# A change to a kernel

A Trainium2 kernel in raw Bass. Each change is traced through the code before it is run; then its result is given, and at the end why.

## The inputs

From the reference program:

~~~python
kernel_name = 'mk_seq_preln_d1_jaxref_r4_9157f5'
~~~

The reference program's inputs, by name, type and shape:

~~~text
L0_attn_hidden_states: float32 [2, 1024, 512]
L0_attn_residual: float32 [2, 512, 512]
L0_attn_W_in: float32 [512, 2368]
L0_attn_conv_w: float32 [1280, 4]
L0_attn_conv_b: float32 [1280]
L0_attn_A_log: float32 [64]
L0_attn_D: float32 [64]
L0_attn_dt_bias: float32 [64]
L0_attn_norm_w: float32 [1024]
L0_attn_W_out: float32 [1024, 512]
L0_attn_mup_vector: float32 [2368]
L0_ffn_gate_w: float32 [1408, 512]
L0_ffn_up_w: float32 [1408, 512]
L0_ffn_down_w: float32 [512, 1408]
L0_ffn_gate_s: float32 [1408]
L0_ffn_up_s: float32 [1408]
L0_ffn_down_s: float32 [512]
~~~

## The kernel

This version passes the check below. Parts that the changes do not touch are left out, as marked.

~~~python
import concourse.bass as bass
from concourse import mybir
from contextlib import ExitStack
import numpy as np
F32 = mybir.dt.float32
F32R = mybir.dt.float32r
I32 = mybir.dt.int32
I16 = mybir.dt.int16
ACT = mybir.ActivationFunctionType
ALU = mybir.AluOpType
P = 128
BATCH, LEN, HID = 2, 1024, 512
D_SSM, STATE, HEADS, TAPS = 1024, 128, 64, 4
HEAD = D_SSM // HEADS
INTER = 1408
EPS = 1e-5
BLOCKS = LEN // P
TOK = BATCH * P
KT = HID // P
ZT = D_SSM // P
CT = ZT + 2
PT = ZT + CT + 1
COLS = PT * P
Q = 64
STEPS = P // Q
GROUPS = 4
GH = HEADS // GROUPS
RING = GROUPS
# ... lines 29 to 32 left out
AHEAD = 1
LOGN = 12
FOLDS = (ZT // 2, ZT // 4, ZT // 8)
C_MUP, C_CW, C_CB, C_D, C_NW, C_DTB, C_ALOG = 0, PT, PT + 4 * CT, PT + 5 * CT, PT + 5 * CT + ZT, PT + 5 * CT + 2 * ZT, PT + 5 * CT + 2 * ZT + 1
C_N = C_ALOG + 1
MT = INTER // P
# ... lines 39 to 60 stand in the diff
        with ExitStack() as place:
            self.cin = sb(place, "cin", [P, CT, STEPS * BATCH, Q + TAPS - 1])
        self.xn_hi = sb(ctx, "x1n_hi", [P, KT, BT], F32R)
        sb(ctx, "past_cin", [P, CT * STEPS * BATCH * (Q + TAPS - 1) - KT * BT])
        with ExitStack() as place:
# ... lines 66 to 75 stand in the diff
        self.x_in, self.scales_in = sem("x1_in"), sem("scales_in")
# ... lines 77 to 93 stand in the diff
        def sem(name):
# ... lines 95 to 110 stand in the diff
        xin = sb("xin", [P, BATCH, HID])
        xres = hand.res
# ... lines 113 to 126 left out
        def pb(name, banks=1):
            return ctx.enter_context(nc.psum_tensor(name, [P, 512 * banks], F32))
        ps_proj = [pb("ps_proj0"), pb("ps_proj1")]
        ps_tok, ps_out = pb("ps_tok"), pb("ps_out")
        ps_x, ps_y = pb("ps_x", 2), pb("ps_y", 2)
# ... lines 132 to 137 left out
        zeroed, filled = sem("zeroed"), sem("filled")
# ... lines 139 to 141 left out
        cum_out, whole_out, whole_in = sem("cum_out"), sem("whole_out"), sem("whole_in")
        x1_out = hand.x1_out
        stats_made, stats_seen, moments_made, eps_added, rstd_made = (
            sem("stats_made"), sem("stats_seen"), sem("moments_made"), sem("eps_added"), sem("rstd_made"))
        xn_made, xn_turned, xn_hi_made, xn_split = sem("xn_made"), sem("xn_turned"), sem("xn_hi_made"), sem("xn_split")
# ... lines 147 to 154 left out
        xpad_made, xw_made, carry_made, carry_scaled, carry_added = (
            sem("xpad_made"), sem("xw_made"), sem("carry_made"), sem("carry_scaled"), sem("carry_added"))
        diffed, clamped, faded, mixed, ring_free = sem("diffed"), sem("clamped"), sem("faded"), sem("mixed"), sem("ring_free")
        update_made, state_faded, state_made = sem("update_made"), sem("state_faded"), sem("state_made")
        skip_made, y_made, gate_made, g_hi_made, g_split, squared, sq_folded = (
# ... lines 160 to 166 stand in the diff
        w_in_t = w_in.rearrange("(k p) n -> p k n", p=P)
        w_out_t = w_out.rearrange("(k p) n -> p k n", p=P)
# ... lines 169 to 185 left out
        def piece(n):
            if n < EVENTS:
                tiles = event_tiles(n)
                cols = slice(tiles[0] * P, (tiles[-1] + 1) * P)
# ... lines 190 to 198 left out
        def col(at):
            return consts[:, at:at + 1]
        def half(b):
# ... lines 202 to 207 stand in the diff
            sp.dma_start(xin[:], x_by_block[0]).then_inc(x_in, 16)
            sp.dma_start(consts[:], packed).then_inc(consts_in, 16)
            for n in range(PIECES):
                raw = piece(n)[2]
# ... lines 212 to 215 left out
                elif n < EVENTS:
                    at = event_tiles(n)[0] * P
# ... lines 218 to 221 left out
            def store_cum(i):
                sp.wait_ge(cum_made, i + 1)
                for j in range(STEPS):
                    sp.dma_start(cum_dram[bass.ds(i, 1), j, :, :].rearrange("a r t -> (a r) t"),
                                 dts[:, CUM, half(j)]).then_inc(cum_out, 16)
            def store_whole(i):
                sp.wait_ge(step_decayed, i + 1)
                sp.dma_start(whole_dram[bass.ds(i, 1), :, :].rearrange("a r j -> r (a j)"), step_decay[:]).then_inc(whole_out, 16)
            def load_whole(i, first):
                sp.wait_ge(whole_out, 16 * i + 16)
                if not first:
                    sp.wait_ge(state_faded, STEPS * i - 1)
                sp.dma_start(whole[:].rearrange("p r j -> p (r j)"),
                             whole_dram[bass.ds(i, 1), :, :].rearrange("a r j -> a (r j)").to_broadcast([P, BATCH * HEADS * STEPS])).then_inc(whole_in, 16)
            def load_cums(i, j, g, opening=False):
                if not opening:
                    sp.wait_ge(ring_free, GROUPS * (STEPS * i + j - 1) + g + 1)
                for b in range(BATCH):
                    src = cum_dram[bass.ds(i, 1), j, b * HEADS + g * GH:b * HEADS + (g + 1) * GH, :].rearrange("a h t -> a (h t)")
                    sp.dma_start(ring[half(b), g, :, :].rearrange(flat),
                                 src.to_broadcast([Q, GH * Q])).then_inc(ring_in[g], 16)
            def load_res(i, j, first):
                if first:
                    sp.wait_ge(lo_made, PIECES)
                else:
                    sp.wait_ge(x1_out[j], 32 * i)
                for b in range(BATCH):
                    sp.dma_start(xres[half(b), j, :],
                                 x_by_step[bass.ds(STEPS * i + j, 1), b, :, :].rearrange("a t h -> (a t) h")).then_inc(xres_in[j], 16)
            def store_x1(i, j):
                sp.wait_ge(x1_made, STEPS * i + j + 1)
                for b in range(BATCH):
                    sp.dma_start(x1_by_step[STEPS * i + j, b, :, :], xres[half(b), j, :]).then_inc(x1_out[j], 16)
# ... lines 255 to 280 stand in the diff
            sp.wait_ge(lo_made, LANDED_RING)
            sp.wait_ge(cum_out, 32)
            for g in range(GROUPS):
                load_cums(0, 0, g, opening=True)
            load_whole(0, True)
            body(0, True, False)
            for i in range(1, BLOCKS - 1):
                body(i, False, False)
# ... lines 289 to 306 stand in the diff
            pool.memset(chain[:], 1.0).then_inc(zeroed, 1)
            pool.memset(cin[:, :, 0:BATCH, 0:TAPS - 1], 0.0).then_inc(zeroed, 1)
            pool.memset(ones[:], 1.0).then_inc(zeroed, 1)
            pool.memset(eps[:], EPS).then_inc(zeroed, 1)
            pool.memset(hand.minus_half[:], -0.5).then_inc(hand.zeroed, 1)
            pool.memset(hand.eps[:], EPS).then_inc(hand.zeroed, 1)
            pool.wait_ge(zeroed, 7)
            pool.affine_select(out=eye[:], in_=eye[:], compare_op=ALU.not_equal, fill=1.0, base=0,
                               pattern=[[-1, P]], channel_multiplier=1).then_inc(filled, 1)
# ... lines 316 to 391 left out
            pool.wait_ge(hand.zeroed, 2)
            pool.wait_ge(hand.moments_made, TT)
            pool.tensor_tensor(hand.spread[:], hand.moments[:, :, 1], hand.eps[:], ALU.add).then_inc(hand.eps_added, 1)
            pool.wait_ge(hand.eps_added, 1)
# ... lines 396 to 401 stand in the diff
            act.activation(neg_a[:], col(C_ALOG), ACT.Exp).then_inc(a_made, 1)
            def weight_hi(n):
                act.wait_ge(raw_in[n], 32 if n == 0 else 16)
                hi, lo, raw = piece(n)
# ... lines 406 to 499 left out
            def square(c):
                act.wait_ge(g_split, c + 1)
                act.wait_ge(ss_made, c)
                if c == 0:
                    act.wait_ge(lo_made, LANDED_SQ)
                act.activation(sq[:].rearrange("p m (b t) -> p m b t", b=BATCH), ps_y_by_tile, ACT.Square).then_inc(squared, 1)
            def mean_square(c, j):
# ... lines 507 to 516 stand in the diff
                    evacuate(i, 6)
# ... lines 518 to 616 left out
            for i in range(1, BLOCKS - 1):
# ... lines 618 to 633 stand in the diff
                dve.wait_ge(hi_made, n + 1)
                hi, lo, raw = piece(n)
                if n < EVENTS:
                    dve.tensor_tensor(lo, raw, hi, ALU.subtract).then_inc(lo_made, 1)
# ... lines 638 to 742 left out
            def gate_lo(c):
                dve.wait_ge(g_hi_made, c + 1)
                dve.tensor_tensor(g_lo[:].rearrange("p m (b t) -> p m b t", b=BATCH), ps_y_by_tile,
                                  g_hi[:].rearrange("p m (b t) -> p m b t", b=BATCH), ALU.subtract).then_inc(g_split, 1)
            def make_x1(c):
                i, j = divmod(c, STEPS)
                dve.wait_ge(out_made, c + 1)
                dve.wait_ge(rs_made, c + 1)
                dve.wait_ge(xres_in[j], 32 * i + 32)
                dve.scalar_tensor_tensor(xres[:, j, :], ps_out[:], rs[:, j:j + 1], xres[:, j, :],
                                         ALU.mult, ALU.add).then_inc(x1_made, 1)
            def body(i, first, last):
# ... lines 755 to 760 stand in the diff
                    weight_lo(9)
                else:
                    make_x1(c - 2)
# ... lines 764 to 780 left out
                if first:
                    for n in range(EVENTS + 2, PIECES):
# ... lines 783 to 803 stand in the diff
                mask_cb(c)
                make_xpad(i, 1)
                if not first:
                    make_x1(c - 2)
# ... lines 808 to 821 left out
                conv_taps(i + 1, CONV_ORDER[8:10])
# ... lines 823 to 843 stand in the diff
                    dve.bn_stats(hand.stats[:, t, :], hand.xin[:, t, :]).then_inc(hand.stats_made, 1)
                dve.wait_ge(hand.stats_made, TT)
                dve.sem_inc(hand.stats_seen, 1)
                for t in range(TT):
                    dve.bn_aggr(hand.moments[:, t, :], hand.stats[:, t, :]).then_inc(hand.moments_made, 1)
            def mlp_normalise():
                dve.wait_ge(hand.rstd_made, 1)
                for t in range(TT):
                    dve.tensor_scalar(hand.xin[:, t, :], hand.xin[:, t, :], hand.moments[:, t, 0:1], hand.rstd[:, t:t + 1],
                                      ALU.subtract, ALU.mult).then_inc(hand.xn_made, 1)
            def mlp_norm_lo(t):
# ... lines 855 to 860 stand in the diff
            weight_lo(1)
# ... lines 862 to 880 left out
            dve.wait_ge(zeroed, 8)
            body(0, True, False)
# ... lines 883 to 897 stand in the diff
                pe.wait_ge(xn_made, 2 * j + b + 1)
                if not opening:
                    pe.wait_ge(evacuated, EVENTS * j - 1 + b)
                for k in range(KT):
                    made = pe.transpose(ps_proj[b][:, k * P:(k + 1) * P], xin[:, b, k * P:(k + 1) * P], eye[:])
                made.then_inc(xn_turned, 1)
            def project(j, e, halves=(0, 1)):
                tiles = event_tiles(e)
                for h in halves[:len(tiles)]:
# ... lines 907 to 912 left out
                    cols = slice(m * P, (m + 1) * P)
# ... lines 914 to 967 left out
            def group(c, g):
                pe.wait_ge(mixed, GROUPS * c + g + 1)
                for q in range(2):
                    for n in range(GH // 8):
                        for pair in range(4):
                            h = 8 * n + 2 * pair + q
                            for b in range(BATCH):
                                at = b * 512 + (2 * g + n) * Q
                                made = pe.matmul(ps_y[32 * pair:32 * pair + 32, at:at + Q], xpad[half(b), g * GH + h, :],
                                                 ring[half(b), g, h, :], start=(c == g == n == q == 0), stop=(q == 1), skip_group_check=True)
                made.then_inc(ring_free, 1)
# ... lines 979 to 1000 left out
            def sum_squares(c):
                pe.wait_ge(sq_folded, len(FOLDS) * (c + 1))
                pe.wait_ge(mixed, min(GROUPS * (c + 2), GROUPS * STEPS * BLOCKS))
                if c % STEPS == 1 and c < STEPS * BLOCKS - 1:
                    pe.wait_ge(tokd_kept, c + 3)
                pe.matmul(ps_ss, sq[:, 0, :], ones[:], start=True, stop=True).then_inc(ss_made, 1)
            FIRST_HALF, SECOND_HALF = range(0, ZT // 2), range(ZT // 2, ZT)
            def body(i, first, last):
# ... lines 1009 to 1043 left out
                    project(i + 1, 2)
                carry(i, 1)
# ... lines 1046 to 1051 stand in the diff
                group(c, 1)
                if not last:
# ... lines 1054 to 1092 left out
            project_out(c, FIRST_HALF)
            mlp_turn(2)
# ... lines 1095 to 1135 stand in the diff
                sp.sem_inc(free, AHEAD)
            for j in range(STEPS):
                sp.wait_ge(x1_out[j], 32 * BLOCKS)
            sp.wait_ge(turned, TT)
            load_x(1)
            def body(j, first, last):
                for t in range(TT):
# ... lines 1143 to 1145 left out
                    sp.wait_ge(stored[t % 2], AHEAD + 16 * (2 * j + t // 2))
                    sp.dma_start(res[:, t % 2, :], x_by_block[bass.ds(j, 1), :, t, :].rearrange("a p h -> (a p) h")).then_inc(res_in[t % 2], 16)
                    if t >= 1:
                        store(j, t - 1)
                store(j, TT - 1)
# ... lines 1151 to 1171 stand in the diff
                pool.wait_ge(eps_added, j + 1)
                pool.tensor_tensor(rstd[:], spread[:], minus_half[:], ALU.pow).then_inc(rstd_made, 1)
            def body(j, first, last):
                if not (first or last):
                    norm_scale(j + 1)
                for t in range(TT):
# ... lines 1178 to 1202 stand in the diff
                    act.wait_ge(gu_made, n + 1)
                    if m >= 2:
# ... lines 1205 to 1227 stand in the diff
                    dve.bn_stats(stats[:, t, :], xin[:, t, :]).then_inc(stats_made, 1)
                dve.wait_ge(stats_made, TT * j + TT)
                dve.sem_inc(stats_seen, 1)
                for t in range(TT):
                    dve.bn_aggr(moments[:, t, :], stats[:, t, :]).then_inc(moments_made, 1)
            def normalise(j):
                dve.wait_ge(rstd_made, j + 1)
                for t in range(TT):
                    dve.tensor_scalar(xin[:, t, :], xin[:, t, :], moments[:, t, 0:1], rstd[:, t:t + 1],
# ... lines 1237 to 1276 stand in the diff
                        norm(j + 1)
                    if m == 5 and not last:
                        normalise(j + 1)
                dve.wait_ge(h_split, MT * j + MT)
                scale_down(j, 0)
                scale_down(j, 1)
                if not last:
                    for t in range(TT):
# ... lines 1285 to 1298 stand in the diff
                    pe.wait_ge(split, TT * j + t - 1)
                for k in range(KT):
                    made = pe.transpose(ps_t[t % 2][:, k * P:(k + 1) * P], xin[:, t, k * P:(k + 1) * P], eye[:])
                made.then_inc(turned, 1)
# ... lines 1303 to 1309 stand in the diff
                if t >= 2:
                    pe.wait_ge(down_scaled, AHEAD + TT * j + t - 1)
                else:
                    pe.wait_ge(down_scaled, AHEAD + TT * j)
                for m in range(MT):
# ... lines 1315 to 1324 stand in the diff
                    if m >= 2:
# ... lines 1326 to 1335 stand in the diff
                down(j, 1, exact)
                if not last:
                    for t in range(TT):
                        turn(j + 1, t)
# ... lines 1340 to 1363 stand in the diff
    a = {name: np.ascontiguousarray(v) for name, v in inputs.items()}
    A, M = "L0_attn_", "L0_ffn_"
    def by_tile(v, width=P):
# ... lines 1367 to 1370 left out
    mixer_consts = np.concatenate([
# ... lines 1372 to 1375 left out
    mlp_scales = np.concatenate([by_tile(a[M + "gate_s"]), by_tile(a[M + "up_s"])], axis=1)
    arrays = {
# ... lines 1378 to 1381 left out
    arrays = {name: np.ascontiguousarray(v) for name, v in arrays.items()}
    nc = bacc.Bacc("TRN2", target_bir_lowering=False, num_devices=1, dynamic_dma_scratch_size=2048)
    d = {name: nc.dram_tensor(name, v.shape, mybir.dt.from_np(v.dtype), kind="ExternalInput").ap() for name, v in arrays.items()}
    out = nc.dram_tensor("out", (BATCH, LEN, HID), F32, kind="ExternalOutput").ap()
# ... lines 1386 to 1394 stand in the diff
~~~

## The check

Each version is built for the chip and then run in the instruction-level simulator with its race detector on. The run must end, and the outputs must be finite and agree with the reference within bounds. A version can fail by a data race, a semaphore race, a deadlock, NaN or inf, wrong values, a read of memory that it has not written, or a refusal by the build. The simulator fills memory that was never written with NaN and refuses most reads of bytes that still belong to an earlier tile.

## Change 1, to the kernel above

~~~diff
--- before.py
+++ after.py
@@ -39,22 +39,24 @@
 BT = 512
 NB = BATCH * LEN // BT
 TT = BT // P
-LOW_PARTS = 12
+LOW_W = 1024
+LOW_EACH = -(-HID * INTER // (P * LOW_W))
+LOW_PARTS = 3 * LOW_EACH
 def log1p_coefficients():
     k = np.arange(LOGN)
     nodes = 0.5 + 0.5 * np.cos(np.pi * (2 * k + 1) / (2 * LOGN))
     cheb = np.polynomial.chebyshev.Chebyshev.fit(nodes, np.log1p(nodes) / nodes, LOGN - 1, domain=[0, 1])
     return [float(c) for c in cheb.convert(kind=np.polynomial.Polynomial, domain=[-1, 1], window=[-1, 1]).coef]
 class Handover:
-    def __init__(self, nc, ctx, x1_dram, gate_w, up_w, down_w):
+    def __init__(self, nc, ctx, x1_dram, gate_w, up_w, down_w, gate_c, up_c, down_c):
         def sb(ctx, name, shape, dt=F32):
             return ctx.enter_context(nc.sbuf_tensor(name, shape, dt))
         def sem(name):
             return ctx.enter_context(nc.semaphore(name))
         with ExitStack() as place:
             self.win_hi, self.win_lo = (sb(place, name, [P, KT, COLS], F32R) for name in ("win_hi", "win_lo"))
-        self.wg, self.wu = sb(ctx, "wg", [P, KT, INTER]), sb(ctx, "wu", [P, KT, INTER])
-        self.wd = sb(ctx, "wd", [P, MT, HID])
+        self.wg, self.wu = sb(ctx, "wg", [P, KT, INTER], F32R), sb(ctx, "wu", [P, KT, INTER], F32R)
+        self.wd = sb(ctx, "wd", [P, MT, HID], F32R)
         self.xin = sb(ctx, "x1_in_sb", [P, TT, HID])
         self.scale_d = sb(ctx, "scale_d", [P, HID])
         assert 2 * KT * COLS == 2 * KT * INTER + MT * HID + TT * HID + HID
@@ -66,10 +68,24 @@
             self.mixer_xn = [sb(place, name, [P, KT, TOK], F32R) for name in ("xn_hi", "xn_lo")]
         self.xn_lo = sb(ctx, "x1n_lo", [P, KT, BT], F32R)
         assert 2 * KT * TOK == KT * BT
+        with ExitStack() as place:
+            self.ring, self.state = sb(place, "ring", [P, RING, GH, Q]), sb(place, "state", [P, BATCH, D_SSM])
+        self.h_hi = sb(ctx, "h_hi", [P, MT, BT], F32R)
+        sb(ctx, "past_state", [P, RING * GH * Q + BATCH * D_SSM - MT * BT])
+        with ExitStack() as place:
+            self.xpad, self.sz = sb(place, "xpad", [P, HEADS, 2 * HEAD]), sb(place, "sz", [P, ZT, BATCH, P])
+            self.rows, self.xw = sb(place, "rows", [P, D_SSM]), sb(place, "xw", [P, D_SSM])
+        self.h_lo = sb(ctx, "h_lo", [P, MT, BT], F32R)
+        sb(ctx, "past_xw", [P, 2 * HEADS * HEAD + ZT * BATCH * P + 2 * D_SSM - MT * BT])
+        with ExitStack() as place:
+            self.cx = sb(place, "cx", [P, CT, STEPS * BATCH, Q])
+        self.silu_g, self.hidden = sb(ctx, "silu_g", [P, 2, BT]), sb(ctx, "hidden", [P, 2, BT])
+        sb(ctx, "past_cx", [P, CT * STEPS * BATCH * Q - 4 * BT])
+        self.eye = sb(ctx, "eye", [P, P])
         self.res = sb(ctx, "res", [P, 2, HID])
         self.scales = sb(ctx, "scales", [P, 2 * MT])
-        self.low_max, self.low_all = sb(ctx, "low_max", [P, LOW_PARTS]), sb(ctx, "low_all", [P, 2])
-        self.low_row, self.low_any = sb(ctx, "low_row", [1, 2, P]), sb(ctx, "low_any", [1, 2])
+        self.low_max, self.low_all = sb(ctx, "low_max", [P, LOW_PARTS]), sb(ctx, "low_all", [P, 1])
+        self.low_row, self.low_any = sb(ctx, "low_row", [1, P]), sb(ctx, "low_any", [1, 1])
         self.stats, self.moments = sb(ctx, "stats2", [P, TT, 6]), sb(ctx, "moments2", [P, TT, 2])
         self.spread, self.rstd = sb(ctx, "spread2", [P, TT]), sb(ctx, "rstd2", [P, TT])
         self.minus_half, self.eps = sb(ctx, "minus_half2", [P, TT]), sb(ctx, "eps2", [P, TT])
@@ -77,17 +93,25 @@
         self.gate_in, self.up_in, self.down_in = sem("gate_in"), sem("up_in"), sem("down_in")
         self.low_max_made, self.low_all_made, self.low_in, self.low_any_made = (
             sem("low_max_made"), sem("low_all_made"), sem("low_in"), sem("low_any_made"))
+        self.low_rows_in, self.low_xin_in, self.weights_kept = sem("low_rows_in"), sem("low_xin_in"), sem("weights_kept")
         self.x1_out = [sem(f"x1_out{j}") for j in range(STEPS)]
+        self.x1_made = sem("x1_made")
         self.zeroed = sem("zeroed2")
         self.stats_made, self.stats_seen, self.moments_made, self.eps_added, self.rstd_made = (
             sem("stats2_made"), sem("stats2_seen"), sem("moments2_made"), sem("eps2_added"), sem("rstd2_made"))
         self.xn_made, self.turned, self.xhi_made, self.split = (
             sem("x1n_made"), sem("x1n_turned"), sem("x1n_hi_made"), sem("x1n_split"))
         self.x1_by_block = x1_dram.rearrange("b l h -> (b l) h").rearrange("(j t p) h -> j p t h", t=TT, p=P)
-        self.gate_t, self.up_t = gate_w.rearrange("(k p) n -> p k n", p=P), up_w.rearrange("(k p) n -> p k n", p=P)
-        self.down_t = down_w.rearrange("(m p) n -> p m n", p=P)
+        self.flat_weights = [w.rearrange("r n -> (r n)").rearrange("(p n) -> p n", p=P) for w in (gate_w, up_w, down_w)]
+        self.flat_copies = [w.rearrange("r n -> (r n)").rearrange("(p n) -> p n", p=P) for w in (gate_c, up_c, down_c)]
+        self.gate_t, self.up_t, self.down_t = (
+            w.rearrange("(k p) n -> p k n", p=P) for w in (gate_c, up_c, down_c))
         self.down_parts = [slice(3 * n, min(3 * n + 3, MT)) for n in range(4)]
-def mixer_phase(nc, x, w_in, w_out, packed, cum_dram, whole_dram, x1_dram, mlp_packed, down_s, hand):
+    def low_part(self, n):
+        w, at = n // LOW_EACH, n % LOW_EACH * LOW_W
+        width = min(LOW_W, HID * INTER // P - at)
+        return self.flat_weights[w][:, at:at + width], width
+def mixer_phase(nc, x, w_in, w_out, packed, cum_dram, whole_dram, x1_dram, mlp_packed, down_s, hand, second):
     with ExitStack() as ctx:
         def sb(name, shape, dt=F32):
             return ctx.enter_context(nc.sbuf_tensor(name, shape, dt))
@@ -95,16 +119,10 @@
             return ctx.enter_context(nc.semaphore(name))
         win_hi, win_lo = hand.win_hi, hand.win_lo
         wout_hi, wout_lo = sb("wout_hi", [P, ZT, HID], F32R), sb("wout_lo", [P, ZT, HID], F32R)
-        ring = sb("ring", [P, RING, GH, Q])
-        eye = sb("eye", [P, P])
+        ring, state, xpad, sz, rows, xw, cx = hand.ring, hand.state, hand.xpad, hand.sz, hand.rows, hand.xw, hand.cx
+        eye = hand.eye
         cin = hand.cin
-        cx = sb("cx", [P, CT, STEPS * BATCH, Q])
-        sz = sb("sz", [P, ZT, BATCH, P])
         xn_hi, xn_lo = hand.mixer_xn
-        xpad = sb("xpad", [P, HEADS, 2 * HEAD])
-        rows = sb("rows", [P, D_SSM])
-        xw = sb("xw", [P, D_SSM])
-        state = sb("state", [P, BATCH, D_SSM])
         skip = sb("skip", [P, ZT, P])
         sq = sb("sq", [P, ZT, P])
         g_hi, g_lo = sb("g_hi", [P, ZT, P], F32R), sb("g_lo", [P, ZT, P], F32R)
@@ -160,7 +178,7 @@
             sem("skip_made"), sem("y_made"), sem("gate_made"), sem("g_hi_made"), sem("g_split"), sem("squared"),
             sem("sq_folded"))
         ss_made, gvar_made, gvar_eps, rs_made, out_made, x1_made = (
-            sem("ss_made"), sem("gvar_made"), sem("gvar_eps"), sem("rs_made"), sem("out_made"), sem("x1_made"))
+            sem("ss_made"), sem("gvar_made"), sem("gvar_eps"), sem("rs_made"), sem("out_made"), hand.x1_made)
         x_by_block = x.rearrange("b (i p) h -> i p b h", p=P)
         x_by_step = x.rearrange("b (c t) h -> c b t h", t=Q)
         x1_by_step = x1_dram.rearrange("b (c t) h -> c b t h", t=Q)
@@ -202,6 +220,8 @@
             return slice(b * Q, (b + 1) * Q)
         def cx_step(m, j):
             return cx[:, m, BATCH * j:BATCH * (j + 1), :].rearrange("p b t -> p (b t)")
+        mlp = second(nc, ctx, hand, ps_g=[ps_x[:, 0:BT], ps_proj[0][:]], ps_u=[ps_x[:, BT:2 * BT], ps_proj[1][:]],
+                     ps_t=[ps_tok[:], ps_out[:]], ps_o=[ps_y[:, 0:BT], ps_y[:, BT:2 * BT]])
         block = ctx.enter_context(nc.Block())
         @block.sync
         def _(sp):
@@ -255,26 +275,49 @@
             def load_x(i):
                 sp.wait_ge(xn_turned, 2 * i)
                 sp.dma_start(xin[:], x_by_block[i]).then_inc(x_in, 16)
+            def keep_weights(n):
+                w, rows_of = n // 2, slice((n % 2) * (P // 2), (n % 2 + 1) * (P // 2))
+                sp.dma_start(hand.flat_copies[w][rows_of, :], hand.flat_weights[w][rows_of, :]).then_inc(hand.weights_kept, 16)
+            def load_low_rows(n, c):
+                sp.wait_ge(carry_added, c)
+                src, width = hand.low_part(n)
+                sp.dma_start(rows[:, 0:width], src).then_inc(hand.low_rows_in, 16)
+            def load_low_xin(n, i):
+                sp.wait_ge(xn_turned, 2 * i + 4)
+                src, width = hand.low_part(n)
+                sp.dma_start(xin[:].rearrange("p b h -> p (b h)")[:, 0:width], src).then_inc(hand.low_xin_in, 16)
             def body(i, first, last):
+                looking = not first and not last
                 if not first:
                     store_x1(i - 1, 0)
                     load_res(i, 0, first)
                 for g in range(GROUPS):
+                    if looking and g == 2:
+                        load_low_rows(3 * (i - 1), STEPS * i)
+                    if looking and g == GROUPS - 1:
+                        load_low_xin(3 * (i - 1) + 1, i)
                     load_cums(i, 1, g)
+                if looking:
+                    keep_weights(i - 1)
                 if first:
                     load_res(i, 0, first)
-                else:
+                if last:
+                    return
+                if not first:
                     store_x1(i - 1, 1)
                 load_res(i, 1, first)
                 if i + 2 < BLOCKS:
+                    if looking:
+                        sp.wait_ge(hand.low_max_made, 3 * (i - 1) + 2)
                     load_x(i + 2)
-                if not last:
-                    store_cum(i + 1)
-                    store_whole(i + 1)
-                    sp.wait_ge(cum_out, 32 * i + 64)
-                    for g in range(GROUPS):
-                        load_cums(i + 1, 0, g)
-                    load_whole(i + 1, False)
+                if looking:
+                    load_low_rows(3 * (i - 1) + 2, STEPS * i + 1)
+                store_cum(i + 1)
+                store_whole(i + 1)
+                sp.wait_ge(cum_out, 32 * i + 64)
+                for g in range(GROUPS):
+                    load_cums(i + 1, 0, g)
+                load_whole(i + 1, False)
             load_x(1)
             store_cum(0)
             store_whole(0)
@@ -289,18 +332,36 @@
             body(BLOCKS - 1, False, True)
             sp.wait_ge(projected, EVENTS * BLOCKS)
             sp.dma_start(hand.xin[:], hand.x1_by_block[0]).then_inc(hand.x_in, 16)
-            for k in range(KT):
-                sp.dma_start(hand.wg[:, k, :], hand.gate_t[:, k, :]).then_inc(hand.gate_in, 16)
-            for k in range(KT):
-                sp.dma_start(hand.wu[:, k, :], hand.up_t[:, k, :]).then_inc(hand.up_in, 16)
+            sp.wait_ge(hand.weights_kept, 16 * 6)
+            sp.dma_start(hand.wg[:, 0, :].bitcast(F32), hand.gate_t[:, 0, :]).then_inc(hand.gate_in, 16)
+            sp.dma_start(hand.wg[:, 1, :].bitcast(F32), hand.gate_t[:, 1, :]).then_inc(hand.gate_in, 16)
             sp.dma_start(hand.scales[:], mlp_packed).then_inc(hand.scales_in, 16)
             sp.dma_start(hand.scale_d[:], down_s.to_broadcast([P, HID])).then_inc(hand.scales_in, 16)
-            for part in hand.down_parts:
-                sp.dma_start(hand.wd[:, part, :], hand.down_t[:, part, :]).then_inc(hand.down_in, 16)
+            store_x1(BLOCKS - 2, 1)
+            load_res(BLOCKS - 1, 1, False)
+            for k in range(2, KT):
+                sp.wait_ge(hand.gate_in, 16 * (k - 1))
+                sp.dma_start(hand.wg[:, k, :].bitcast(F32), hand.gate_t[:, k, :]).then_inc(hand.gate_in, 16)
+            for k in range(KT):
+                if k < 2:
+                    sp.wait_ge(hand.gate_in, 16 * (KT - 1 + k))
+                else:
+                    sp.wait_ge(hand.up_in, 16 * (k - 1))
+                sp.dma_start(hand.wu[:, k, :].bitcast(F32), hand.up_t[:, k, :]).then_inc(hand.up_in, 16)
+            for n, part in enumerate(hand.down_parts):
+                if n < 2:
+                    sp.wait_ge(hand.up_in, 16 * (KT - 1 + n))
+                else:
+                    sp.wait_ge(hand.down_in, 16 * (n - 1))
+                sp.dma_start(hand.wd[:, part, :].bitcast(F32), hand.down_t[:, part, :]).then_inc(hand.down_in, 16)
             sp.wait_ge(hand.low_all_made, 1)
-            sp.dma_start(hand.low_row[:, 0, :], hand.low_all[:, 0:1]).then_inc(hand.low_in, 16)
+            sp.dma_start(hand.low_row[:], hand.low_all[:]).then_inc(hand.low_in, 16)
+            store_x1(BLOCKS - 1, 0)
+            store_x1(BLOCKS - 1, 1)
+            mlp.sync(sp)
         @block.gpsimd
         def _(pool):
+            mlp.gpsimd_ahead(pool)
             pool.memset(minus_half[:], -0.5).then_inc(zeroed, 1)
             pool.memset(eye[:], 0.0).then_inc(zeroed, 1)
             pool.memset(causal[:], 1.0).then_inc(zeroed, 1)
@@ -396,6 +457,7 @@
             pool.tensor_tensor(hand.rstd[:], hand.spread[:], hand.minus_half[:], ALU.pow).then_inc(hand.rstd_made, 1)
             fold_squares(STEPS * BLOCKS - 1)
             rms_scale(STEPS * BLOCKS - 1, 1)
+            mlp.gpsimd(pool)
         @block.scalar
         def _(act):
             act.wait_ge(consts_in, 16)
@@ -507,10 +569,6 @@
                 act.wait_ge(ss_made, c + 1)
                 act.wait_ge(rs_made, c)
                 act.activation(gvar[:, j:j + 1], ps_ss, ACT.Copy, scale=1.0 / D_SSM).then_inc(gvar_made, 1)
-            def store_x1(i, j):
-                act.wait_ge(x1_made, STEPS * i + j + 1)
-                for b in range(BATCH):
-                    act.dma_start(x1_by_step[STEPS * i + j, b, :, :], xres[half(b), j, :]).then_inc(x1_out[j], 16)
             def body(i, first, last):
                 c = STEPS * i
                 if not first:
@@ -618,16 +676,17 @@
                 body(i, False, False)
             body(BLOCKS - 1, False, True)
             c = STEPS * BLOCKS - 1
-            store_x1(BLOCKS - 1, 0)
-            square(c)
             def mlp_norm_hi(t):
                 act.wait_ge(hand.turned, t + 1)
                 act.activation(hand.xn_hi[:, :, t * P:(t + 1) * P], ps_proj[t % 2][:].rearrange("p (k t) -> p k t", k=KT),
                                ACT.Copy).then_inc(hand.xhi_made, 1)
-            for t in range(TT):
-                mlp_norm_hi(t)
+            mlp_norm_hi(0)
+            mlp_norm_hi(1)
+            square(c)
+            mlp_norm_hi(2)
+            mlp_norm_hi(3)
             mean_square(c, 1)
-            store_x1(BLOCKS - 1, 1)
+            mlp.scalar(act)
         @block.vector
         def _(dve):
             def weight_lo(n):
@@ -755,6 +814,8 @@
                 c = STEPS * i
                 if not first:
                     gate_lo(c - 1)
+                if i >= 2:
+                    low_rows_max(3 * (i - 2) + 2)
                 mask_cb(c)
                 make_xpad(i, 0)
                 if first:
@@ -783,21 +844,28 @@
                         weight_lo(n)
                 make_y(c)
                 gate(i, 0)
+                if last:
+                    all_low_max()
+                elif not first:
+                    low_rows_max(3 * (i - 1))
+                    low_xin_max(3 * (i - 1) + 1)
                 c = STEPS * i + 1
                 gate_lo(c - 1)
                 if last:
-                    make_x1(c - 2)
                     mask_cb(c)
                     make_xpad(i, 1)
                     mix(c, 0)
                     scale_carry(i, 1)
+                    make_x1(c - 2)
                     for g in range(1, GROUPS):
                         mix(c, g)
+                    any_low()
                     mlp_stats()
-                    gate_low_max()
-                    mlp_normalise()
                     make_y(c)
                     gate(i, 1)
+                    mlp_normalise()
+                    gate_lo(c)
+                    make_x1(c - 1)
                     return
                 for n in range(1, 4):
                     soft(i + 1, n)
@@ -823,21 +891,24 @@
                 update_state(c, 1)
                 make_y(c)
                 gate(i, 1)
-            def low_halves_max(at, raw):
+            def low_halves_max(n, raw):
                 low = raw.bitcast(I16).rearrange("p (n half) -> p n half", half=2)[:, :, 0]
-                dve.tensor_reduce(hand.low_max[:, at:at + 1], low, mybir.AxisListType.X, ALU.max,
+                dve.tensor_reduce(hand.low_max[:, n:n + 1], low, mybir.AxisListType.X, ALU.max,
                                   apply_absolute_value=True).then_inc(hand.low_max_made, 1)
-            def gate_low_max():
-                for k in range(KT):
-                    dve.wait_ge(hand.gate_in, 16 * KT)
-                    low_halves_max(k, hand.wg[:, k, :])
-            def up_low_max():
-                for k in range(KT):
-                    dve.wait_ge(hand.up_in, 16 * KT)
-                    low_halves_max(KT + k, hand.wu[:, k, :])
-                dve.wait_ge(hand.low_max_made, 2 * KT)
-                dve.tensor_reduce(hand.low_all[:, 0:1], hand.low_max[:, 0:2 * KT], mybir.AxisListType.X, ALU.max,
+            def low_rows_max(n):
+                dve.wait_ge(hand.low_rows_in, 16 * (n // 3 + n // 3 + (n % 3 == 2) + 1))
+                low_halves_max(n, rows[:, 0:hand.low_part(n)[1]])
+            def low_xin_max(n):
+                dve.wait_ge(hand.low_xin_in, 16 * (n // 3 + 1))
+                low_halves_max(n, xin[:].rearrange("p b h -> p (b h)")[:, 0:hand.low_part(n)[1]])
+            def all_low_max():
+                dve.wait_ge(hand.low_max_made, LOW_PARTS)
+                dve.tensor_reduce(hand.low_all[:], hand.low_max[:], mybir.AxisListType.X, ALU.max,
                                   apply_absolute_value=True).then_inc(hand.low_all_made, 1)
+            def any_low():
+                dve.wait_ge(hand.low_in, 16)
+                dve.tensor_reduce(hand.low_any[:], hand.low_row[:], mybir.AxisListType.X, ALU.max,
+                                  apply_absolute_value=True).then_inc(hand.low_any_made, 1)
             def mlp_stats():
                 dve.wait_ge(hand.x_in, 16)
                 for t in range(TT):
@@ -855,6 +926,7 @@
                 dve.wait_ge(hand.xhi_made, t + 1)
                 dve.tensor_tensor(hand.xn_lo[:, :, t * P:(t + 1) * P], ps_proj[t % 2][:].rearrange("p (k t) -> p k t", k=KT),
                                   hand.xn_hi[:, :, t * P:(t + 1) * P], ALU.subtract).then_inc(hand.split, 1)
+            mlp.vector_ahead(dve)
             norm_stats(0)
             weight_lo(0)
             normalise(0)
@@ -883,15 +955,10 @@
             for i in range(1, BLOCKS - 1):
                 body(i, False, False)
             body(BLOCKS - 1, False, True)
-            gate_lo(STEPS * BLOCKS - 1)
-            make_x1(STEPS * BLOCKS - 2)
             for t in range(TT):
                 mlp_norm_lo(t)
-            up_low_max()
             make_x1(STEPS * BLOCKS - 1)
-            dve.wait_ge(hand.low_in, 16)
-            dve.tensor_reduce(hand.low_any[:, 0:1], hand.low_row[:, 0, :], mybir.AxisListType.X, ALU.max,
-                              apply_absolute_value=True).then_inc(hand.low_any_made, 1)
+            mlp.vector(dve)
         @block.tensor
         def _(pe):
             def turn_xn(j, b, opening=False):
@@ -1046,6 +1113,12 @@
                 if not last:
                     project(i + 1, 3)
                 add_carry(c)
+                if last:
+                    for g in range(GROUPS):
+                        group(c, g)
+                    project_out(c - 1)
+                    sum_squares(c - 1)
+                    return
                 group(c, 0)
                 if not last:
                     project(i + 1, 4)
@@ -1095,41 +1168,30 @@
             mlp_turn(3)
             sum_squares(c)
             project_out(c, SECOND_HALF)
-def mlp_phase(nc, out, hand):
-    with ExitStack() as ctx:
-        def sb(name, shape, dt=F32):
-            return ctx.enter_context(nc.sbuf_tensor(name, shape, dt))
+            mlp.tensor(pe)
+class Second:
+    def __init__(self, nc, ctx, out, hand, ps_g, ps_u, ps_t, ps_o):
         def sem(name):
             return ctx.enter_context(nc.semaphore(name))
         wg, wu, wd = hand.wg, hand.wu, hand.wd
-        wg_hi, wu_hi, wd_hi = sb("wg_hi", [P, KT, INTER], F32R), sb("wu_hi", [P, KT, INTER], F32R), sb("wd_hi", [P, MT, HID], F32R)
-        h_hi, h_lo = sb("h_hi", [P, MT, BT], F32R), sb("h_lo", [P, MT, BT], F32R)
-        silu_g, hidden = sb("silu_g", [P, 2, BT]), sb("hidden", [P, 2, BT])
+        h_hi, h_lo, silu_g, hidden = hand.h_hi, hand.h_lo, hand.silu_g, hand.hidden
         xn_hi, xn_lo, xin, res = hand.xn_hi, hand.xn_lo, hand.xin, hand.res
         scales, scale_d = hand.scales, hand.scale_d
-        eye = sb("eye2", [P, P])
+        eye = hand.eye
         minus_half, eps = hand.minus_half, hand.eps
         stats, moments, spread, rstd = hand.stats, hand.moments, hand.spread, hand.rstd
-        pb = [ctx.enter_context(nc.psum_tensor(f"pb{n}", [P, BT], F32)) for n in range(8)]
-        ps_g, ps_u, ps_t, ps_o = pb[0:2], pb[2:4], pb[4:6], pb[6:8]
         x_in, x1_out, scales_in = hand.x_in, hand.x1_out, hand.scales_in
-        low_row_in = sem("low_row_in")
         res_in, stored = [sem("res_in0"), sem("res_in1")], [sem("stored0"), sem("stored1")]
-        zeroed, filled = sem("zeroed3"), sem("filled2")
         stats_made, stats_seen, moments_made, eps_added, rstd_made = (
             hand.stats_made, hand.stats_seen, hand.moments_made, hand.eps_added, hand.rstd_made)
         xn_made, turned, xhi_made, split = hand.xn_made, hand.turned, hand.xhi_made, hand.split
-        up_hi_made, down_hi_made = sem("up_hi_made"), sem("down_hi_made")
         gu_made, silu_made, hidden_made, hhi_made, h_split = sem("gu_made"), sem("silu_made"), sem("hidden_made"), sem("hhi_made"), sem("h_split")
         down_made, down_scaled, out_ready = sem("down_made"), sem("down_scaled"), sem("out_ready")
         x_by_block = hand.x1_by_block
         out_by_block = out.rearrange("b l h -> (b l) h").rearrange("(j t p) h -> j p t h", t=TT, p=P)
         def t_cols(t):
             return slice(t * P, (t + 1) * P)
-        FIRST_TILES = 3
-        block = ctx.enter_context(nc.Block())
-        @block.sync
-        def _(sp):
+        def sync(sp):
             def load_x(j):
                 sp.dma_start(xin[:], x_by_block[bass.ds(j, 1)].rearrange("a p t h -> (a p) t h")).then_inc(x_in, 16)
             for free in stored:
@@ -1151,21 +1213,15 @@
             def store(j, t):
                 sp.wait_ge(out_ready, AHEAD + TT * j + t + 1)
                 sp.dma_start(out_by_block[bass.ds(j, 1), :, t, :].rearrange("a p h -> (a p) h"), res[:, t % 2, :]).then_inc(stored[t % 2], 16)
-            sp.wait_ge(hand.low_all_made, 2)
-            sp.dma_start(hand.low_row[:, 1, :], hand.low_all[:, 1:2]).then_inc(low_row_in, 16)
             body(0, True, False)
             with sp.Fori(1, NB - 1) as j:
                 body(j, False, False)
             body(NB - 1, False, True)
             for n in range(2):
                 sp.wait_ge(stored[n], AHEAD + 16 * 2 * NB)
-        @block.gpsimd
-        def _(pool):
+        def gpsimd_ahead(pool):
             pool.sem_inc(out_ready, AHEAD)
-            pool.memset(eye[:], 0.0).then_inc(zeroed, 1)
-            pool.wait_ge(zeroed, 1)
-            pool.affine_select(out=eye[:], in_=eye[:], compare_op=ALU.not_equal, fill=1.0, base=0,
-                               pattern=[[-1, P]], channel_multiplier=1).then_inc(filled, 1)
+        def gpsimd(pool):
             def norm_scale(j):
                 pool.wait_ge(moments_made, TT * j + TT)
                 pool.tensor_tensor(spread[:], moments[:, :, 1], eps[:], ALU.add).then_inc(eps_added, 1)
@@ -1178,25 +1234,15 @@
                     pool.wait_ge(down_scaled, AHEAD + TT * j + t + 1)
                     pool.wait_ge(res_in[t % 2], 16 * (2 * j + t // 2 + 1))
                     pool.tensor_tensor(res[:, t % 2, :], res[:, t % 2, :], hidden[:, t % 2, :], ALU.add).then_inc(out_ready, 1)
-            pool.wait_ge(hand.down_in, 16 * len(hand.down_parts))
-            for m in range(MT):
-                pool.tensor_copy(wd_hi[:, m, :], wd[:, m, :]).then_inc(down_hi_made, 1)
             norm_scale(1)
             body(0, True, False)
             with pool.Fori(1, NB - 1) as j:
                 body(j, False, False)
             body(NB - 1, False, True)
-        @block.scalar
-        def _(act):
-            def weights_hi(m):
-                cols = t_cols(m)
-                act.wait_ge(hand.gate_in, 16 * KT)
-                act.activation(wg_hi[:, :, cols], wg[:, :, cols], ACT.Copy).then_inc(up_hi_made, 1)
-                act.wait_ge(hand.up_in, 16 * KT)
-                act.activation(wu_hi[:, :, cols], wu[:, :, cols], ACT.Copy).then_inc(up_hi_made, 1)
+        def scalar(act):
             def norm_hi(j, t):
                 act.wait_ge(turned, TT * j + t + 1)
-                act.activation(xn_hi[:, :, t_cols(t)], ps_t[t % 2][:].rearrange("p (k t) -> p k t", k=KT), ACT.Copy).then_inc(xhi_made, 1)
+                act.activation(xn_hi[:, :, t_cols(t)], ps_t[t % 2].rearrange("p (k t) -> p k t", k=KT), ACT.Copy).then_inc(xhi_made, 1)
             def body(j, first, last):
                 for m in range(MT):
                     n = MT * j + m
@@ -1205,23 +1251,21 @@
                         act.wait_ge(hidden_made, AHEAD + n - 1)
                     else:
                         act.wait_ge(hidden_made, AHEAD + MT * j)
-                    act.activation(silu_g[:, m % 2, :], ps_g[m % 2][:], ACT.Silu, scale=scales[:, m:m + 1]).then_inc(silu_made, 1)
-                    if first and m + FIRST_TILES < MT:
-                        weights_hi(m + FIRST_TILES)
+                    act.activation(silu_g[:, m % 2, :], ps_g[m % 2], ACT.Silu, scale=scales[:, m:m + 1]).then_inc(silu_made, 1)
                     act.wait_ge(hidden_made, AHEAD + n + 1)
                     act.activation(h_hi[:, m, :], hidden[:, m % 2, :], ACT.Copy).then_inc(hhi_made, 1)
                 if not last:
                     for t in range(TT):
                         norm_hi(j + 1, t)
-            for m in range(FIRST_TILES):
-                weights_hi(m)
             act.wait_ge(scales_in, 32)
             body(0, True, False)
             with act.Fori(1, NB - 1) as j:
                 body(j, False, False)
             body(NB - 1, False, True)
-        @block.vector
-        def _(dve):
+        def vector_ahead(dve):
+            for free in (hidden_made, down_scaled):
+                dve.sem_inc(free, AHEAD)
+        def vector(dve):
             def norm(j):
                 dve.wait_ge(x_in, 16 * j + 16)
                 for t in range(TT):
@@ -1237,40 +1281,23 @@
                                       ALU.subtract, ALU.mult).then_inc(xn_made, 1)
             def norm_lo(j, t):
                 dve.wait_ge(xhi_made, TT * j + t + 1)
-                dve.tensor_tensor(xn_lo[:, :, t_cols(t)], ps_t[t % 2][:].rearrange("p (k t) -> p k t", k=KT),
+                dve.tensor_tensor(xn_lo[:, :, t_cols(t)], ps_t[t % 2].rearrange("p (k t) -> p k t", k=KT),
                                   xn_hi[:, :, t_cols(t)], ALU.subtract).then_inc(split, 1)
             def scale_down(j, t):
                 dve.wait_ge(down_made, TT * j + t + 1)
                 if t >= 2:
                     dve.wait_ge(out_ready, AHEAD + TT * j + t - 1)
-                dve.tensor_tensor(hidden[:, t % 2, :], ps_o[t % 2][:], scale_d[:], ALU.mult).then_inc(down_scaled, 1)
-            def down_low_max(n):
-                dve.wait_ge(hand.down_in, 16 * len(hand.down_parts))
-                low = wd[:, hand.down_parts[n], :].bitcast(I16).rearrange("p m (n half) -> p m n half", half=2)[:, :, :, 0]
-                dve.tensor_reduce(hand.low_max[:, 2 * KT + n:2 * KT + n + 1], low, mybir.AxisListType.XY, ALU.max,
-                                  apply_absolute_value=True).then_inc(hand.low_max_made, 1)
-            def all_low_max():
-                dve.wait_ge(hand.low_max_made, LOW_PARTS)
-                dve.tensor_reduce(hand.low_all[:, 1:2], hand.low_max[:, 2 * KT:], mybir.AxisListType.X, ALU.max,
-                                  apply_absolute_value=True).then_inc(hand.low_all_made, 1)
+                dve.tensor_tensor(hidden[:, t % 2, :], ps_o[t % 2], scale_d[:], ALU.mult).then_inc(down_scaled, 1)
             def body(j, first, last):
                 for m in range(MT):
                     n = MT * j + m
-                    if first and m == MT - 1:
-                        dve.wait_ge(low_row_in, 16)
-                        dve.tensor_reduce(hand.low_any[:, 1:2], hand.low_row[:, 1, :], mybir.AxisListType.X, ALU.max,
-                                          apply_absolute_value=True).then_inc(hand.low_any_made, 1)
                     dve.wait_ge(silu_made, n + 1)
                     if m >= 2:
                         dve.wait_ge(h_split, n - 1)
                     else:
                         dve.wait_ge(out_ready, AHEAD + TT * j)
-                    dve.scalar_tensor_tensor(hidden[:, m % 2, :], ps_u[m % 2][:], scales[:, MT + m:MT + m + 1],
+                    dve.scalar_tensor_tensor(hidden[:, m % 2, :], ps_u[m % 2], scales[:, MT + m:MT + m + 1],
                                              silu_g[:, m % 2, :], ALU.mult, ALU.mult).then_inc(hidden_made, 1)
-                    if first and m < len(hand.down_parts):
-                        down_low_max(m)
-                    if first and m == len(hand.down_parts):
-                        all_low_max()
                     dve.wait_ge(hhi_made, n + 1)
                     dve.tensor_tensor(h_lo[:, m, :], hidden[:, m % 2, :], h_hi[:, m, :], ALU.subtract).then_inc(h_split, 1)
                     if m == 2 and not last:
@@ -1285,14 +1312,11 @@
                         norm_lo(j + 1, t)
                 scale_down(j, 2)
                 scale_down(j, 3)
-            for free in (hidden_made, down_scaled):
-                dve.sem_inc(free, AHEAD)
             body(0, True, False)
             with dve.Fori(1, NB - 1) as j:
                 body(j, False, False)
             body(NB - 1, False, True)
-        @block.tensor
-        def _(pe):
+        def tensor(pe):
             def turn(j, t):
                 pe.wait_ge(xn_made, TT * j + t + 1)
                 if t >= 2:
@@ -1303,7 +1327,7 @@
             def product(out_ps, w, cols, exact):
                 for k in range(KT):
                     for x in (xn_hi, xn_lo):
-                        a, b = (w[0][:, k, cols], x[:, k, :]) if exact else (w[1][:, k, cols], x[:, k, :].bitcast(F32))
+                        a, b = (w[:, k, cols], x[:, k, :]) if exact else (w[:, k, cols].bitcast(F32), x[:, k, :].bitcast(F32))
                         made = pe.matmul(out_ps, a, b, start=(k == 0 and x is xn_hi), stop=(k == KT - 1 and x is xn_lo))
                 return made
             def down(j, t, exact):
@@ -1315,10 +1339,10 @@
                     if t == 0 and m >= MT - 2:
                         pe.wait_ge(h_split, MT * j + m + 1)
                     for h in (h_hi, h_lo):
-                        a, b = (h[:, m, t_cols(t)], wd_hi[:, m, :]) if exact else (h[:, m, t_cols(t)].bitcast(F32), wd[:, m, :])
-                        made = pe.matmul(ps_o[t % 2][:], a, b, start=(m == 0 and h is h_hi), stop=(m == MT - 1 and h is h_lo))
+                        a, b = (h[:, m, t_cols(t)], wd[:, m, :]) if exact else (h[:, m, t_cols(t)].bitcast(F32), wd[:, m, :].bitcast(F32))
+                        made = pe.matmul(ps_o[t % 2], a, b, start=(m == 0 and h is h_hi), stop=(m == MT - 1 and h is h_lo))
                 made.then_inc(down_made, 1)
-            def gate_up(j, exact, first=False):
+            def gate_up(j, exact):
                 pe.wait_ge(split, TT * j + TT)
                 for m in range(MT):
                     n = MT * j + m
@@ -1326,10 +1350,8 @@
                         pe.wait_ge(hidden_made, AHEAD + n - 1)
                     else:
                         pe.wait_ge(hidden_made, AHEAD + MT * j)
-                    if first:
-                        pe.wait_ge(up_hi_made, 2 * m + 2)
-                    product(ps_g[m % 2][:], (wg_hi, wg), t_cols(m), exact)
-                    product(ps_u[m % 2][:], (wu_hi, wu), t_cols(m), exact).then_inc(gu_made, 1)
+                    product(ps_g[m % 2], wg, t_cols(m), exact)
+                    product(ps_u[m % 2], wu, t_cols(m), exact).then_inc(gu_made, 1)
             def finish(j, last, exact):
                 pe.wait_ge(h_split, MT * j + MT - 2)
                 down(j, 0, exact)
@@ -1340,24 +1362,23 @@
                 down(j, 2, exact)
                 down(j, 3, exact)
             def rest(exact):
+                gate_up(0, exact)
+                pe.wait_ge(hand.down_in, 16 * len(hand.down_parts))
                 finish(0, False, exact)
                 with pe.Fori(1, NB - 1) as j:
                     gate_up(j, exact)
                     finish(j, False, exact)
                 gate_up(NB - 1, exact)
                 finish(NB - 1, True, exact)
-            pe.wait_ge(filled, 1)
+            pe.wait_ge(hand.gate_in, 16 * KT)
+            pe.wait_ge(hand.up_in, 16 * KT)
             pe.wait_ge(hand.low_any_made, 1)
-            with pe.If(pe.value_load(hand.low_any[:, 0:1].bitcast(I32)) == 0):
-                gate_up(0, True, True)
-            with pe.Else():
-                gate_up(0, False, True)
-            pe.wait_ge(hand.low_any_made, 2)
-            pe.wait_ge(down_hi_made, MT)
-            with pe.If(pe.value_load(hand.low_any[:, 1:2].bitcast(I32)) == 0):
+            with pe.If(pe.value_load(hand.low_any[:].bitcast(I32)) == 0):
                 rest(True)
             with pe.Else():
                 rest(False)
+        self.sync, self.gpsimd_ahead, self.gpsimd, self.scalar = sync, gpsimd_ahead, gpsimd, scalar
+        self.vector_ahead, self.vector, self.tensor = vector_ahead, vector, tensor
 def kernel(**inputs):
     import concourse.bacc as bacc
     from concourse.bass_utils import run_bass_kernel_spmd
@@ -1386,9 +1407,10 @@
     cum_dram = nc.dram_tensor("cum_dram", (BLOCKS, STEPS, BATCH * HEADS, Q), F32, kind="Internal").ap()
     whole_dram = nc.dram_tensor("whole_dram", (BLOCKS, BATCH * HEADS, STEPS), F32, kind="Internal").ap()
     x1_dram = nc.dram_tensor("x1_dram", (BATCH, LEN, HID), F32, kind="Internal").ap()
+    copies = [nc.dram_tensor(name + "_copy", arrays[name].shape, F32, kind="Internal").ap() for name in ("gate_w", "up_w", "down_w")]
     with ExitStack() as ctx:
-        hand = Handover(nc, ctx, x1_dram, d["gate_w"], d["up_w"], d["down_w"])
-        mixer_phase(nc, d["x"], d["w_in"], d["w_out"], d["mixer_consts"], cum_dram, whole_dram, x1_dram, d["mlp_scales"], d["down_s"], hand)
-        mlp_phase(nc, out, hand)
+        hand = Handover(nc, ctx, x1_dram, d["gate_w"], d["up_w"], d["down_w"], *copies)
+        mixer_phase(nc, d["x"], d["w_in"], d["w_out"], d["mixer_consts"], cum_dram, whole_dram, x1_dram, d["mlp_scales"], d["down_s"], hand,
+                    lambda nc, ctx, hand, **banks: Second(nc, ctx, out, hand, **banks))
     r = run_bass_kernel_spmd(nc, [arrays], core_ids=[0])
     return r.results[0]["out"]
~~~

### Trace

1. The hunks in order.
- Constants: LOW_W=1024, LOW_EACH=ceil(5632/1024)=6, LOW_PARTS=18.
- Handover: wg, wu, wd become F32R. h_hi overlays ring/state, h_lo overlays xpad/sz/rows/xw, and silu_g/hidden overlay cx. eye is shared, low_* is resized, and there are three new semaphores plus x1_made.
- Weights: flat views, DRAM copies, and `low_part`.
- Mixer: takes its buffers from hand, and `Second` reuses its PSUM.
- SP: weight copies, low loads into rows and xin, x1 stores moved from ACT, throttled weight loads.
- Pool: calls the second phase's parts.
- ACT: x1 stores leave, and square moves between the mlp_norm_hi calls.
- DVE: low-half maxima spread over bodies 1..7, with the last body reordered.
- PE: last body's groups grouped together.
- MLP: hi copies and their semaphores removed, one If.
- kernel(): three internal DRAM tensors.

2. Do the overlays fit?
- ring 4096 + state 2048 = 6144 elements, against h_hi 5632 + pad 512.
- xpad 2048 + sz 2048 + rows 1024 + xw 1024 = 6144, against 5632 + 512.
- cx is 2560, against 2048 + 512.
All three match. The old phase-two buffers are gone, so the SBUF peak barely moves.

3. Who last touches the overlaid bytes? silu_g waits on `gu_made`, which PE issues after its final `sum_squares(c)` and `project_out(c, SECOND_HALF)`. Those depend on gate_lo(15) and the squares, hence on make_y and the groups reading ring and xpad. h_hi and h_lo are written later still, after hidden. The chain through step 15 covers them as far as the printed lines show.

4. PSUM reuse.
- `ps_g=[ps_x[:, 0:BT], ps_proj[0][:]]`: gate_up waits `split >= 4`, after norm_lo has read both ps_proj banks.
- ps_t uses ps_tok and ps_out. turn(1,·) waits for xn_made from DVE, which comes after make_x1(15) in DVE's stream.
- ps_o is ps_y. Its last readers, square(15) and gate_lo(15), precede sum_squares(15).
Each bank slice is 512 fp32 and one bank wide.

5. Part numbering. Bodies i=1..6 load 3(i-1), +1 and +2, so 0..17. DVE reduces 0 and 1 in body 1; 2, 3, 4 in body 2; and 17 at the head of body 7. `all_low_max` waits for 18 and gets 18. The width is 1024, or 512 at offset 5120, and fits both rows and xin.

6. Can a rows load hit live carry data? `load_low_rows(0, 2)` waits `carry_added >= 2`. If step 0 has no carry, as `first` suggests, that is step 2's carry. `low_rows_max(0)` stands before `scale_carry(1,1)` on DVE, and the second load waits carry_added >= 3, after that scale_carry. The defining lines are left out; the printed order agrees. The low_rows_in targets are 16, 32, 48, and so on, with one transfer in flight at a time.

7. xin: `load_low_xin` waits `xn_turned >= 2i+4`, 6 at i=1, so block 2 has been turned. load_x(3) then waits low_max_made >= 2, and at i=2 >= 5, matching the counts in step 5. At i=6 no later load_x follows. PE turns block i+1 before carry(i,1), so the early wait makes no cycle with ring group 3.

8. Last body, deadlock? SP leaves body 7 early, waits for projected, loads hand.xin (x1 blocks 0..3, whose stores earlier load_res waits cover), then store_x1(6,1) waits x1_made >= 14. DVE makes 14 with make_x1(13), before any_low. SP's load_res(7,1) waits x1_out[1] >= 224, seven stores of 32. low_in follows the weights and needs no later DVE work. PE reaches group(15,3) independently of low_in, then project_out(14). make_x1(14) waits out_made 15. mlp_normalise feeds turns 0 and 1, and ACT's norm_hi(0), norm_hi(1) precede square. norm_lo after gate_lo(15) frees turns 2 and 3. No cycle appears among the visible lines.

9. Weight copies: keep_weights(0..5) add 96 and `wait_ge(hand.weights_kept, 16 * 6)` takes the full total, so the copied DRAM bytes exist before gate_t is read. The F32R destinations are bitcast to F32, so no cast DMA is asked of SP. A rule that an F32R operand needs a rounding producer is not something the Trainium skill says. The exact branch is taken only when all low halves are zero.

10. The throttled loads. SP issues wg[0] and wg[1], each `.then_inc(hand.gate_in, 16)`, with nothing between them ordering their completions. At k=2 comes `sp.wait_ge(hand.gate_in, 16 * (k - 1))`, target 16. Which increments meet it? Taken alone, the engine parts of wg[0] can supply all 16, but so can a mixture from wg[0] and wg[1]. The Trainium skill's DMA page states that two DMAs in flight sharing one semaphore let an intermediate multiple pass before the first has landed, and that completion is not FIFO per issuing engine.

11. Does another wait fix that order? store_x1(6,1) and load_res(7,1) stand between and wait on x1_made and x1_out, not on the semaphore of the weight transfers; whether the full x1_out count, of stores that SP issues after wg[0] and wg[1], covers those two as well is left open. For wu, k=0 waits gate_in >= 48 and k=1 waits 64; k=2 waits up_in >= 16 after two wu loads. wd repeats this with up_in 48 and 64, then down_in 16 and 32. So several waits are partial targets met by different increments.

12. Is data harmed? The k=2 load writes wg[:, 2, :], disjoint from k=0 and 1, and PE waits for the full 64, 64 and 64 before reading. The values survive, and the throttle is only pacing. The semaphore itself remains ambiguous at a wait, independently of the data. Visible neighbours avoid this: raw_in[n], ring_in[g], xres_in[j], stored[t % 2], and full totals on cum_out and x1_out. The removed code waited only for 16*KT.

13. low_row: `[1, P]` from `[P, 1]`, waited for once at 16. The reduce output [1,1] is read by PE after low_any_made 1. scales_in waits for the full 32. These close.

14. Weighing: memory ordering, overlays, counts and progress hold on the printed lines. The one remaining fault is the partial waits on gate_in, up_in and down_in, met first at k=2. They do not spoil the numbers, but a race detector that judges semaphores would be expected to object there. The forecast is a semaphore race, with some doubt whether pacing-only waits are reported.

Verdict before the run: it fails with a semaphore race (chance of passing: 37 in 100).

### Result

The version failed with a semaphore race.

~~~text
SemaphoreRace: SP (I-492) waits for semaphore $102 gate_in >= 48, which can be met by SP (I-488) (incremented it to 48) and also by SP (I-490) (incremented it to 64): on hardware the wait may pass after either.
~~~

## Trying a fix

Step 11 names it: SP's I-492 is the `wu` k=0 wait, `gate_in >= 48`; I-488 (`wg` k=2, to 48) and I-490 (`wg` k=3, to 64) are both in flight. Its partial waits on `up_in` and `down_in` repeat this. Pacing by completed pairs waits only for issued totals.

~~~diff
--- before.py
+++ after.py
@@ -340,18 +340,18 @@
             store_x1(BLOCKS - 2, 1)
             load_res(BLOCKS - 1, 1, False)
+            sp.wait_ge(hand.gate_in, 16 * 2)
             for k in range(2, KT):
-                sp.wait_ge(hand.gate_in, 16 * (k - 1))
                 sp.dma_start(hand.wg[:, k, :].bitcast(F32), hand.gate_t[:, k, :]).then_inc(hand.gate_in, 16)
             for k in range(KT):
-                if k < 2:
-                    sp.wait_ge(hand.gate_in, 16 * (KT - 1 + k))
-                else:
-                    sp.wait_ge(hand.up_in, 16 * (k - 1))
+                if k == 0:
+                    sp.wait_ge(hand.gate_in, 16 * KT)
+                elif k == 2:
+                    sp.wait_ge(hand.up_in, 16 * k)
                 sp.dma_start(hand.wu[:, k, :].bitcast(F32), hand.up_t[:, k, :]).then_inc(hand.up_in, 16)
             for n, part in enumerate(hand.down_parts):
-                if n < 2:
-                    sp.wait_ge(hand.up_in, 16 * (KT - 1 + n))
-                else:
-                    sp.wait_ge(hand.down_in, 16 * (n - 1))
+                if n == 0:
+                    sp.wait_ge(hand.up_in, 16 * KT)
+                elif n == 2:
+                    sp.wait_ge(hand.down_in, 16 * n)
                 sp.dma_start(hand.wd[:, part, :].bitcast(F32), hand.down_t[:, part, :]).then_inc(hand.down_in, 16)
             sp.wait_ge(hand.low_all_made, 1)
~~~

Each pacing wait now asks for 32 or 64, exactly what has been issued on its semaphore, and every later increment is ordered after the wait. At most two weight loads stay in flight. The new waits need only transfers already issued, so they add no cycle, and the final totals that PE reads stay 64. The main risk is a second fault that this message hid, in the overlays or the low-half loads, whose users stand partly in left-out lines. Chance of passing: 76 in 100.

The patched version passed the check.

The run confirms that the SP waits now pass the race check and that the message hid no second fault that the check finds; the patched version was not run on a chip. The patch cures the fault: each wait asks for all that was issued on its semaphore. It gives up the sliding window of two loads, since a new pair starts only when both of the last have landed. The changed waits on the three semaphores were not tested apart.

## Why change 1 failed

The message names one wait that two increments can meet, and the Trainium skill's page "DMA: Bandwidth & Descriptors" says that two DMAs in flight on one semaphore can fill a partial count together. The rule behind the check is that a wait for at least a count is sound if each increment that it does not count is ordered after the wait, or after the increments that it counted. Before the change SP did not pace these loads, and every wait on `gate_in`, `up_in` and `down_in` asked for the full total.

The race spoils no data: the waits only pace loads with disjoint destinations, and PE waited for the full 64 on `gate_in`, `up_in` and `down_in`. What could slip is the pacing, since a wait may pass before the load that it was meant to await has landed; this was not run on a chip.

The trace in hindsight. Steps 10 and 11 decided it, and what they look for holds at `gate_in >= 48`: two loads in flight on one semaphore and a partial target. Step 14 is false about where the checker objects ("met first at k=2"): the reported wait is `gate_in >= 48`, before `wu[:, 0, :]`, while k=2 waits for 16. The 16 of step 10 is a partial target too. Why 16 and 32 were not reported is not settled. The result settles step 14's doubt whether pacing-only waits are reported: they are. Steps 3, 6, 7 and 8 leaned on left-out lines; the patched version keeps those parts and passes.

To carry over. When DMA loads are throttled by waits on a semaphore they share, check at each wait that no load outside its count is already issued on that semaphore, unless that load's increment is ordered after the increments that the wait counts, even if the wait only paces and guards no data.
